# A change to a kernel

A Trainium2 kernel in raw Bass. Each change is traced through the code before it is run; then its result is given, and at the end why.

## The inputs

From the reference program:

~~~python
kernel_name = 'mk_seq_preln_d1_jaxref_r2_18dd4c'
_drawn_inputs = setup_inputs
def setup_inputs(seed: int=0):
    np.random.seed(seed)
    _w = jnp.asarray
    def _L0_attn_setup():
        import jax, jax.numpy as jnp
        import numpy as np
        N_HEADS = 16
        WINDOW = 128
        def _sliding_window_bias(seq_len: int) -> jnp.ndarray:
            i = jnp.arange(seq_len)[:, None]
            j = jnp.arange(seq_len)[None, :]
            allowed = jnp.abs(i - j) <= WINDOW
            return jnp.where(allowed, 0.0, -jnp.inf).astype(jnp.float32)
        key = jax.random.key(seed)
        ks = jax.random.split(key, 6)
        B, S, D = (2, 1024, 512)
        std = 0.02
        x = jax.random.normal(ks[0], (B, S, D), dtype=jnp.float32)
        wq = jax.random.normal(ks[1], (D, D), dtype=jnp.float32) * std
        wk = jax.random.normal(ks[2], (D, D), dtype=jnp.float32) * std
        wv = jax.random.normal(ks[3], (D, D), dtype=jnp.float32) * std
        wo = jax.random.normal(ks[4], (D, D), dtype=jnp.float32) * std
        bq = jnp.zeros((D,), jnp.float32)
        bk = jnp.zeros((D,), jnp.float32)
        bv = jnp.zeros((D,), jnp.float32)
        bo = jnp.zeros((D,), jnp.float32)
        return {'x': x, 'wq': wq, 'bq': bq, 'wk': wk, 'bk': bk, 'wv': wv, 'bv': bv, 'wo': wo, 'bo': bo}
    _L0_attn_in = _L0_attn_setup()
    def _L0_ffn_setup():
        import jax, jax.numpy as jnp
        import numpy as np
        IN_FEATURES = 512
        OUT_FEATURES = 512
        B, S = (8, 2048)
        key = jax.random.key(seed)
        kx, kw = jax.random.split(key)
        x = jax.random.normal(kx, (B, S, IN_FEATURES), dtype=jnp.float32)
        weight = jax.random.normal(kw, (OUT_FEATURES, IN_FEATURES), dtype=jnp.float32) * 0.1
        bias = jnp.zeros((OUT_FEATURES,), dtype=jnp.float32)
        return {'x': x, 'weight': weight, 'bias': bias}
    _L0_ffn_in = _L0_ffn_setup()
    _d = {'L0_attn_x': _L0_attn_in['x'], 'L0_attn_wq': _L0_attn_in['wq'], 'L0_attn_bq': _L0_attn_in['bq'], 'L0_attn_wk': _L0_attn_in['wk'], 'L0_attn_bk': _L0_attn_in['bk'], 'L0_attn_wv': _L0_attn_in['wv'], 'L0_attn_bv': _L0_attn_in['bv'], 'L0_attn_wo': _L0_attn_in['wo'], 'L0_attn_bo': _L0_attn_in['bo'], 'L0_ffn_weight': _L0_ffn_in['weight'], 'L0_ffn_bias': _L0_ffn_in['bias']}
    _x0 = _d['L0_attn_x']
    _d['L0_attn_x'] = jax.random.normal(jax.random.fold_in(jax.random.key(seed), 1), (4, 2048, 512), dtype=_x0.dtype)
    del _x0
    return _d
def setup_inputs(seed=0):
    import zlib
    import numpy as np
    out = dict(_drawn_inputs(seed))
    spreads = {'L0_attn_bq': (0.0, 0.8),
     'L0_attn_bk': (0.0, 0.8),
     'L0_attn_bv': (0.0, 0.1),
     'L0_attn_bo': (0.0, 0.1),
     'L0_ffn_bias': (0.0, 0.1)}
    factors = {'L0_attn_wq': 7.621, 'L0_attn_wk': 7.45, 'L0_attn_wv': 3.438}
    for name, (base, spread) in spreads.items():
        noise = np.random.default_rng([zlib.crc32(name.encode()), seed]).standard_normal(out[name].shape)
        drawn = base * np.exp(spread * noise) if base else spread * noise
        out[name] = jnp.asarray(drawn.astype(out[name].dtype))
    for name, factor in factors.items():
        out[name] = (out[name] * factor).astype(out[name].dtype)
    return out
~~~

## The kernel

This version passes the check below. Parts that the changes do not touch are left out, as marked.

~~~python
from contextlib import ExitStack
import concourse.bass as bass
from concourse import mybir
F32 = mybir.dt.float32
F32R = mybir.dt.float32r
BF16 = mybir.dt.bfloat16
ALU = mybir.AluOpType
ACT = mybir.ActivationFunctionType
AX_X = mybir.AxisListType.X
P = 128
BATCH, SEQ, D = 4, 2048, 512
HEADS = 16
DH = D // HEADS
SCALE = DH ** -0.5
EPS = 1e-5
KT = D // P
GROUPS = D // P
HG = P // DH
ROWS = BATCH * SEQ
BLOCKS = ROWS // P
CB = 4
CHUNKS = BLOCKS // CB
CHUNK = CB * P
SLOTS = CB * GROUPS
# ... lines 25 to 37 stand in the diff
        for u in PLAN[s]:
            kind, i = u[0], int(u[1:] or 0)
            if kind == "O" and first and s < GROUPS:
                continue
# ... lines 42 to 47 stand in the diff
HI_FULL = sum(k in WITH_HI for _, k, _ in FULL)
def preln_block_kernel(nc, x, wq, bq, wk, bk, wv, bv, wo, bo, wf, bf, out):
    rows = x.rearrange("b s d -> (b s) d")
    x_blocks = rows.rearrange("(t p) d -> p t d", p=P)
    out_blocks = out.rearrange("b s d -> (b s) d").rearrange("(t p) d -> p t d", p=P)
    ctx = ExitStack()
    with ctx:
        def sb(name, shape, dt):
            return ctx.enter_context(nc.sbuf_tensor(name, shape, dt))
        def sem(name):
            return ctx.enter_context(nc.semaphore(name))
        w_hi = {m: sb(f"w{m}_hi", [P, KT, D], F32R) for m in "qkvo"}
        w_lo = {m: sb(f"w{m}_lo", [P, KT, D], F32R) for m in "qkvo"}
        ternary = sb("ternary", [P, KT, D], BF16)
# ... lines 62 to 68 left out
        probs = sb("probs", [P, 2 * HG, WIN], F32)
        PT_W = HG * WIN + P
        probs_t = sb("probs_t", [P, 2, PT_W], F32)
# ... lines 72 to 74 left out
        x_in = sb("x_in", [P, CB, D], F32)
# ... lines 76 to 78 left out
        bias_f = sb("bias_f", [P, D], F32)
        bias_q = sb("bias_q", [P, GROUPS], F32)
        bias_k = sb("bias_k", [P, GROUPS], F32)
        ident = sb("ident", [P, P], F32)
# ... lines 83 to 89 left out
        row_sum = sb("row_sum", [P, 2 * HG], F32)
        inv_sum = sb("inv_sum", [P, 2, HG], F32)
        spread = sb("spread", [P, 2, HG, DH], F32)
# ... lines 93 to 99 stand in the diff
        rstd1 = sb("rstd1", [P, BLOCKS + 1], F32)
        q_scale = sb("q_scale", [P, BLOCKS + 1], F32)
        peak = sb("peak", [P, 2, BLOCKS + 1], F32)
        banks = [ctx.enter_context(nc.psum_tensor(f"bank{i}", [P, 512], F32)) for i in range(8)]
        scores = banks[0:4]
# ... lines 105 to 110 stand in the diff
        consts = sem("consts")
# ... lines 112 to 118 stand in the diff
        eps_done = sem("eps_done")
        rstd_done = sem("rstd_done")
        normed = sem("normed")
# ... lines 122 to 126 left out
        turned = sem("turned")
        out_even = sem("out_even")
        out_odd = sem("out_odd")
        pv_done = sem("pv_done")
# ... lines 131 to 133 left out
        unit_done = sem("unit_done")
        unit_high = sem("unit_high")
        unit_free = sem("unit_free")
        res_loaded = [sem(f"res_loaded{i}") for i in range(2)]
        res_ready = sem("res_ready")
        x1_bn = sem("x1_bn")
# ... lines 140 to 149 stand in the diff
        y_biased = sem("y_biased")
        y_turned = sem("y_turned")
# ... lines 152 to 158 stand in the diff
            eng.sem_inc(held)
        UNIT0 = len(HEAD_START) - 1
        HI0 = sum(u[0] in WITH_HI for u in HEAD_START)
        def units(c, first, last):
            lst, hi = [], 0
            base = UNIT0 + c * len(FULL) + (1 if first else 0)
# ... lines 165 to 170 left out
        def steps(eng, step):
            step(0, 0, True, False, None)
            step(1, 1, False, False, None)
            with eng.Fori(0, (CHUNKS - 4) // 2) as pair:
                step(pair * 2 + 2, 0, False, False, pair)
                step(pair * 2 + 3, 1, False, False, pair)
            step(CHUNKS - 2, 0, False, False, None)
# ... lines 178 to 188 stand in the diff
        y_bank_m = [scores[2 + i] for i in range(2)]
        def previous_out(c, first, last, q):
            if q > 0:
                if first and q == 1:
# ... lines 193 to 202 left out
        def _(sp):
            def load_x(c):
                sp.dma_start(x_in[:, :, :], x_blocks[:, bass.ds(c * CB, CB), :]).then_inc(x_loaded, 16)
# ... lines 206 to 215 stand in the diff
                        sp.dma_start(bias_k[:, :], bk.rearrange("(t p) -> p t", p=P)).then_inc(b_loaded, 16)
                    for dst, src in ((bias_v, bv), (bias_o, bo), (bias_f, bf)):
                        sp.dma_start(dst[:, :], src.partition_broadcast(P)).then_inc(b_loaded, 16)
# ... lines 219 to 224 stand in the diff
            def step(c, half, first, last, pair):
                us = units(c, first, last)
                for s, kind, i, u, _ in us:
# ... lines 228 to 235 stand in the diff
                        b = c * CB - 1 + q
                        store_x1(b, parity, u)
                        if not (first and q == 1):
                            sp.wait_ge(x1_stored[1 - parity], half_count(b, 1 - parity))
                        sp.wait_ge(x1_done, count(b))
                        load_res(b + 1, 1 - parity)
            def half_count(b, parity):
                if isinstance(b, int):
                    return 8 * (b + 1 if parity == 0 else b)
                return b * 8 + (8 if parity == 0 else 0)
            steps(sp, step)
# ... lines 247 to 267 stand in the diff
            def made(ins):
# ... lines 269 to 285 stand in the diff
                                         fill=MASKED, base=0, pattern=[[-1, P]], channel_multiplier=1))
            pool.wait_ge(consts, n_const)
            made(nc.gpsimd.tensor_copy(mask_first[:, :], mask[:, :]))
            made(nc.gpsimd.tensor_copy(mask_last[:, :], mask[:, :]))
            made(nc.gpsimd.tensor_copy(prev_kinds[:, 0, :], mask[:, 0:P]))
# ... lines 291 to 312 stand in the diff
                nc.gpsimd.tensor_tensor(att_lo[:, :, :], att[:, parity, :, :], att_hi[:, :, :].bitcast(F32),
                                        ALU.subtract).then_inc(att_low, 1)
            def repeat(n, parity):
                pool.wait_ge(inv_done, n + 1)
                pool.wait_ge(turned, count((n - 1) * HG))
# ... lines 318 to 320 left out
            def step(c, half, first, last, pair):
                for s in range(SLOTS):
# ... lines 323 to 325 left out
                    if s % GROUPS == 1 and not (first and q == 0):
                        b = c * CB - 1 + q
                        low(b, (q + 1) % 2, previous_out(c, first, last, q))
# ... lines 329 to 362 stand in the diff
                                   pj[:, :].rearrange("p (t r) -> p t r", t=KT)).then_inc(unit_high, 1)
                elif kind == "Q":
                    nc.scalar.activation(q_hi[:, i, :], pj[:, :], ACT.Identity, bias=bias_q[:, i:i + 1]).then_inc(unit_high, 1)
# ... lines 366 to 376 stand in the diff
                    act.wait_ge(pv_done, count(n - 1))
                nc.scalar.copy(probs_t[:, parity, h * WIN:(h + 1) * WIN], t_bank[0][:, 0:WIN]).then_inc(out_even, 1)
            def slot(n, parity, has_previous, early):
# ... lines 380 to 417 left out
        def _(dve):
            n_bn = 0
            def block_stats(i, k):
                nc.vector.bn_stats(bn[:, i % 2, :], x_in[:, i, :]).then_inc(bn_done, 1)
                dve.wait_ge(bn_done, k * CB + i + 1)
                hold(dve)
                nc.vector.bn_aggr(ln_stat[:, i, :], bn[:, i % 2, :]).then_inc(stat_done, 1)
            def norm(i, k):
                nc.vector.tensor_scalar(x_in[:, i, :], x_in[:, i, :], ln_stat[:, i, 0:1], ln_rstd[:, i:i + 1],
                                        ALU.subtract, ALU.mult).then_inc(normed, 1)
# ... lines 428 to 464 stand in the diff
                    nc.vector.tensor_tensor(cols, pj[:, :].rearrange("p (t r) -> p t r", t=KT),
                                            xt_hi[:, :, i * P:(i + 1) * P].bitcast(F32), ALU.subtract).then_inc(unit_free, 1)
                elif kind in "QK":
                    dve.wait_ge(unit_high, hi + 1)
                    hi_t, lo_t, bias = (q_hi, q_lo, bias_q) if kind == "Q" else (k_hi, k_lo, bias_k)
                    cols = slice(0, CHUNK) if kind == "Q" else slice(half * CHUNK, (half + 1) * CHUNK)
                    nc.vector.scalar_tensor_tensor(out=lo_t[:, i, cols], in0=pj[:, :], scalar=bias[:, i:i + 1],
                                                   in1=hi_t[:, i, cols].bitcast(F32), op0=ALU.add,
                                                   op1=ALU.subtract).then_inc(unit_free, 1)
# ... lines 474 to 479 stand in the diff
                dve.wait_ge(unit_done, u + 1)
                dve.wait_ge(res_ready, b + 1)
                hold(dve)
                nc.vector.tensor_tensor_reduce(out=x_res[:, parity, :], in0=pj[:, :], in1=x_res[:, parity, :], scale=1.0,
                                               scalar=-FAR, op0=ALU.add, op1=ALU.max,
                                               accum_out=stat[:, 2:3]).then_inc(unit_free, 1)
                dve.wait_ge(unit_free, u + 1)
                nc.vector.bn_stats(bn[:, parity, :], x_res[:, parity, :]).then_inc(x1_bn, 1)
                nc.vector.tensor_reduce(stat[:, 3:4], x_res[:, parity, :], AX_X, ALU.min).then_inc(x1_bn, 1)
# ... lines 489 to 501 stand in the diff
            dve.wait_ge(rstd_done, 2)
            for i in range(CB):
                norm(i, 1)
            def copy_odd(n, parity, h):
                dve.wait_ge(turned, n * HG + h + 1)
                if h == 1:
                    dve.wait_ge(pv_done, count(n - 1))
# ... lines 509 to 528 left out
            def step(c, half, first, last, pair):
# ... lines 530 to 538 left out
                for s in range(SLOTS):
# ... lines 540 to 557 left out
                    maximum(n, parity, 3, m)
                    no_more = isinstance(c, int) and c + 2 >= CHUNKS
                    if 8 <= s < 12 and not no_more:
# ... lines 561 to 566 stand in the diff
                        elif t == s and kind != "X":
                            finish(kind, i, u, hi_no, 1 - half)
                    if s >= 12 and not no_more:
                        if s == 12:
                            dve.wait_ge(rstd_done, c + 3)
# ... lines 572 to 575 left out
                lo = 1 if first else 0
                nc.vector.tensor_copy(stats[:, bass.ds(c * CB + lo, CB - lo), :],
                                      x1_stat[:, half, lo:CB, :]).then_inc(stat_kept, 1)
# ... lines 579 to 584 left out
            copy_odd(last_slot, 1, 3)
            normalise(last_slot, 1, GROUPS - 1, 1)
            finish_out(0, 0, BLOCKS - 1, UNIT0 + (CHUNKS - 1) * len(FULL) + len(step_units(False, True)))
# ... lines 588 to 594 stand in the diff
            nc.vector.tensor_tensor(peak[:, 0, 1:], peak[:, 0, 1:], peak[:, 1, 1:], ALU.max).then_inc(tail, 1)
            dve.wait_ge(tail, 3)
# ... lines 597 to 603 stand in the diff
            nc.vector.tensor_tensor(small[:, 8:9], small[:, 1:2], small[:, 6:7], ALU.mult).then_inc(tail, 1)
# ... lines 605 to 655 stand in the diff
                        last = nc.tensor.transpose(pj[:, t * P:(t + 1) * P], x_in[:, i, t * P:(t + 1) * P], ident[:, :])
                elif kind in "QK":
                    hi, lo = w_hi[kind.lower()], w_lo[kind.lower()]
                    cols = slice(i * P, (i + 1) * P)
                    last = product(pj[:, :], lambda t: hi[:, t, cols], lambda t: lo[:, t, cols],
                                   lambda t: xt_hi[:, t, :], lambda t: xt_lo[:, t, :])
                elif kind == "V":
                    cols = slice(i * P, (i + 1) * P)
                    last = product(pj[:, :], lambda t: xt_hi[:, t, cols], lambda t: xt_lo[:, t, cols],
                                   lambda t: w_hi["v"][:, t, :], lambda t: w_lo["v"][:, t, :])
                elif kind == "O":
# ... lines 667 to 675 stand in the diff
                pieces = []
                for at, k in enumerate(slots):
                    if pieces and pieces[-1][1] == k * P:
# ... lines 679 to 682 left out
            def score(n, q, g, half):
                _, pieces = window(q, half)
                rows_q = slice(q * P, (q + 1) * P)
                for k, (a, b) in enumerate(((q_hi, k_hi), (q_lo, k_hi), (q_hi, k_lo))):
                    for h in range(HG):
# ... lines 688 to 690 left out
                        for j, (lo, hi, at) in enumerate(pieces):
                            last = nc.tensor.matmul(scores[h][:, at:at + hi - lo], a[part, g, rows_q], b[part, g, lo:hi],
# ... lines 693 to 696 left out
            def turn(n, parity, h):
# ... lines 698 to 702 left out
                for j in range(3):
                    last = nc.tensor.transpose(t_bank[h % 2][:, j * P:(j + 1) * P],
                                               probs[:, parity * HG + h, j * P:(j + 1) * P], ident[:, :])
                if h == HG - 1:
                    pe.wait_ge(spread_done, n + 1)
                    last = nc.tensor.transpose(t_bank[1][:, WIN:WIN + P],
# ... lines 709 to 753 left out
            def turn_ints(b, j):
                pe.wait_ge(y_int, b + 1)
                pe.wait_ge(y_copied, count(b - 1))
                for t in range(KT):
                    last = nc.tensor.transpose(y_bank_t[j][:, t * P:(t + 1) * P], int_rows[:, j, t * P:(t + 1) * P],
                                               ident_b[:, :])
                last.then_inc(y_turned, 1)
            def multiply(b, j):
                pe.wait_ge(y_copied, b + 1)
                pe.wait_ge(y_done, count(b - 1))
                for t in range(KT):
                    last = nc.tensor.matmul(y_bank_m[j][:, :], int_cols[:, j, t * P:(t + 1) * P], ternary[:, t, :],
# ... lines 766 to 774 left out
                multiply(t * 2, 0)
                turn_ints(t * 2 + 2, 0)
                multiply(t * 2 + 1, 1)
# ... lines 778 to 784 stand in the diff
def kernel(**inputs):
    import numpy as _np
    import concourse.bacc as _bacc
# ... lines 788 to 791 left out
    for name in _INS:
        a = _np.ascontiguousarray(inputs[name])
        arrays[f"in_{name}_dram"] = a
        args.append(nc.dram_tensor(f"in_{name}_dram", a.shape, _mybir.dt.from_np(a.dtype), kind="ExternalInput").ap())
    shape, dtype = _OUT
    args.append(nc.dram_tensor("out_0_dram", shape, _mybir.dt.from_np(_np.dtype(dtype)), kind="ExternalOutput").ap())
# ... lines 798 to 800 left out
~~~

## The check

Each version is built for the chip and then run in the instruction-level simulator with its race detector on. The run must end, and the outputs must be finite and agree with the reference within bounds. A version can fail by a data race, a semaphore race, a deadlock, NaN or inf, wrong values, a read of memory that it has not written, or a refusal by the build. The simulator fills memory that was never written with NaN and refuses most reads of bytes that still belong to an earlier tile. The race detector takes semaphore waits and drains, with what follows from them, as order. Queue order serves between TensorE's matmuls and transposes, except in the row-tile case below; on another engine it does not order a compute instruction's write after an earlier compute instruction's read, whatever the distance. It also counts as data races, when nothing orders them, two engines on one PSUM bank and 32-partition quadrant, reads included; two matmuls from different row tiles of one tiling mode into one bank and quadrant; and two Pool instructions in which different Q7 cores both read or both write the same 16 partitions, the cores being counted from each operand's start partition. A wait on an engine's compute instruction covers its earlier compute instructions. Most reads of SBUF or PSUM bytes last written under another tensor's name are refused, padding included.

## Change 1, to the kernel above

~~~diff
--- before.py
+++ after.py
@@ -25,13 +25,19 @@
 RING = 2 * CB
 WIN = 3 * P
 SEQ_CHUNKS = SEQ // CHUNK
+PAIRS = 4
+YR = 2 * PAIRS
+AHEAD = 3
 MASKED = -1e30
 FAR = 3e38
 ROUND = 1.5 * 2.0 ** 23
 QMAX, QMIN = 127.0, -128.0
 PLAN = {0: ["Q2"], 1: ["Q3"], 2: ["X0", "O"], 3: ["X1", "V0"], 4: ["X2", "V1"], 5: ["X3", "K0"], 6: ["O"],
         7: ["K1"], 8: ["K2"], 9: ["K3"], 10: ["O"], 11: ["V2"], 12: ["V3"], 13: ["Q0"], 14: ["O"], 15: ["Q1"]}
-HEAD_START = ["X0", "X1", "X2", "X3", "K0", "K1", "K2", "K3", "V0", "V1", "V2", "V3", "Q0", "Q1"]
+HEAD = ["wk", "wv", "X0", "X1", "X2", "X3", "wq", "K0", "K1", "K2", "K3", "wo", "V0", "V1", "V2", "V3", "Q0", "Q1"]
+HEAD_START = [name for name in HEAD if name[0] != "w"]
+WEIGHTS = [name[1] for name in HEAD if name[0] == "w"]
+LAST_PLAN = {9: "W0", 11: "W1", 12: "W2", 13: "W3"}
 def step_units(first, last):
     out = []
     for s in range(SLOTS):
@@ -42,6 +48,8 @@
             if last and not (kind == "O" or (kind == "Q" and i >= 2)):
                 continue
             out.append((s, kind, i))
+        if last and s in LAST_PLAN:
+            out.append((s, "W", int(LAST_PLAN[s][1:])))
     return out
 FULL = step_units(False, False)
 WITH_HI = "XKQ"
@@ -93,7 +101,8 @@
         bn = sb("bn", [P, 2, 6], F32)
         ln_stat = sb("ln_stat", [P, CB, 2], F32)
         ln_rstd = sb("ln_rstd", [P, CB], F32)
-        minus_half = sb("minus_half", [P, BLOCKS + 1], F32)
+        minus_half = sb("minus_half", [P, CB], F32)
+        epsilon = sb("epsilon", [P, CB], F32)
         x1_stat = sb("x1_stat", [P, 2, CB, 4], F32)
         stats = sb("stats", [P, BLOCKS + 1, 4], F32)
         small = sb("small", [P, 16], F32)
@@ -105,6 +114,7 @@
         t_bank = banks[4:6]
         o_bank = banks[6]
         pj = banks[7]
+        head_bank = [banks[7], banks[6], banks[5], banks[4]]
         w_loaded = [sem(f"w_loaded{i}") for i in range(2)]
         b_loaded = sem("b_loaded")
         held = sem("held")
@@ -112,7 +122,10 @@
         w_turned = sem("w_turned")
         w_high = sem("w_high")
         w_split = sem("w_split")
-        w_abs = sem("w_abs")
+        wf_loaded = sem("wf_loaded")
+        w_sums = sem("w_sums")
+        w_scale = sem("w_scale")
+        w_below = sem("w_below")
         x_loaded = sem("x_loaded")
         bn_done = sem("bn_done")
         stat_done = sem("stat_done")
@@ -140,10 +153,12 @@
         x1_done = sem("x1_done")
         x1_stored = [sem(f"x1_stored{i}") for i in range(2)]
         stat_kept = sem("stat_kept")
+        x1_var = sem("x1_var")
+        x1_rstd = sem("x1_rstd")
         masks_set = sem("masks_set")
         tail = sem("tail")
         tail_pool = sem("tail_pool")
-        y_loaded = [sem(f"y_loaded{i}") for i in range(4)]
+        y_loaded = [sem(f"y_loaded{i}") for i in range(PAIRS)]
         y_shift = sem("y_shift")
         y_round = sem("y_round")
         y_int = sem("y_int")
@@ -152,7 +167,7 @@
         y_copied = sem("y_copied")
         y_mm = sem("y_mm")
         y_done = sem("y_done")
-        y_stored = [sem(f"y_stored{i}") for i in range(4)]
+        y_stored = [sem(f"y_stored{i}") for i in range(PAIRS)]
         def count(value):
             return max(value, 0) if isinstance(value, int) else value
         def hold(eng):
@@ -178,11 +193,15 @@
             step(CHUNKS - 1, 1, False, True, None)
         stage = [probs[:, :, :].rearrange("p a b -> p (a b)")[:, 0:KT * D].rearrange("p (t n) -> p t n", t=KT),
                  probs_t[:, :, :].rearrange("p a b -> p (a b)")[:, 0:KT * D].rearrange("p (t n) -> p t n", t=KT)]
-        weights = [("q", wq), ("k", wk), ("v", wv), ("o", wo), ("f", wf)]
+        weights = {"q": wq, "k": wk, "v": wv, "o": wo}
         NW = len(weights)
-        y_in = x_in
-        y_t = [probs[:, :, :].rearrange("p a b -> p (a b)")[:, i * D:(i + 1) * D] for i in range(2)]
-        y_base = [probs_t[:, :, :].rearrange("p a b -> p (a b)")[:, i * D:(i + 1) * D] for i in range(4)]
+        wf_stage = x_in
+        flat_probs = probs[:, :, :].rearrange("p a b -> p (a b)")[:, 0:CB * D].rearrange("p (b n) -> p b n", b=CB)
+        y_in_pair = [t[:, i:i + 2, :] for t in (x_in, flat_probs) for i in range(0, CB, 2)]
+        y_in = [y_in_pair[i // 2][:, i % 2, :] for i in range(YR)]
+        y_t = [probs_t[:, :, :].rearrange("p a b -> p (a b)")[:, i * D:(i + 1) * D] for i in range(4)]
+        y_base_pair = [v[:, 2 * i:2 * i + 2, :] for i in range(PAIRS)]
+        y_base = [v[:, i, :] for i in range(YR)]
         int_rows, int_cols = (att[:, i, :, :].rearrange("p g r -> p (g r)").bitcast(BF16).rearrange("p (i n) -> p i n", i=2)
                               for i in range(2))
         y_bank_t = [scores[i][:, 0:D // 2].bitcast(BF16) for i in range(2)]
@@ -206,10 +225,10 @@
             def load_res(b, parity):
                 sp.dma_start(x_res[:, parity, :], x_blocks[:, bass.ds(b, 1), :]).then_inc(res_loaded[parity], 16)
             load_x(0)
-            for i, (_, w) in enumerate(weights):
+            for i, m in enumerate(WEIGHTS):
                 if i >= 2:
-                    sp.wait_ge(w_turned, count(KT * (i - 1)))
-                sp.dma_start(stage[i % 2], w.rearrange("(t p) n -> p t n", p=P)).then_inc(w_loaded[i % 2], 16)
+                    sp.wait_ge(w_turned, KT * (i - 1))
+                sp.dma_start(stage[i % 2], weights[m].rearrange("(t p) n -> p t n", p=P)).then_inc(w_loaded[i % 2], 16)
                 if i == 0:
                     with nc.allow_non_contiguous_dma(reason="four columns of biases"):
                         sp.dma_start(bias_q[:, :], bq.rearrange("(t p) -> p t", p=P)).then_inc(b_loaded, 16)
@@ -219,6 +238,8 @@
             load_res(0, 0)
             sp.wait_ge(unit_done, CB)
             load_x(1)
+            def load_y(p, i):
+                sp.dma_start(y_in_pair[i], out_blocks[:, bass.ds(p * 2, 2), :]).then_inc(y_loaded[i], 16)
             def store_x1(b, parity, done):
                 sp.wait_ge(unit_free, done + 1)
                 sp.dma_start(out_blocks[:, bass.ds(b, 1), :], x_res[:, parity, :]).then_inc(x1_stored[parity], 16)
@@ -228,8 +249,13 @@
                     if kind == "X" and i == CB - 1:
                         sp.wait_ge(unit_done, u + 1)
                         if isinstance(c, int) and c + 2 >= CHUNKS:
-                            continue
-                        load_x(c + 2)
+                            sp.dma_start(wf_stage[:, :, :], wf.rearrange("(t p) n -> p t n", p=P)).then_inc(wf_loaded, 16)
+                        else:
+                            load_x(c + 2)
+                    if kind == "W" and i == KT - 1:
+                        sp.wait_ge(unit_done, u + 1)
+                        load_y(0, 0)
+                        load_y(1, 1)
                     if kind == "O":
                         q = s // GROUPS
                         parity = (q + 1) % 2
@@ -247,21 +273,20 @@
             store_x1(BLOCKS - 1, 1, UNIT0 + (CHUNKS - 1) * len(FULL) + len(step_units(False, True)))
             sp.wait_ge(x1_stored[0], 16 * BLOCKS // 2)
             sp.wait_ge(x1_stored[1], 16 * BLOCKS // 2)
-            def load_y(b, i):
-                sp.dma_start(y_in[:, i, :], out_blocks[:, bass.ds(b, 1), :]).then_inc(y_loaded[i], 16)
-            def store_y(b, i):
-                sp.wait_ge(y_done, b + 1)
-                sp.dma_start(out_blocks[:, bass.ds(b, 1), :], y_base[i]).then_inc(y_stored[i], 16)
-            for i in range(CB):
-                load_y(i, i)
-            with sp.Fori(0, BLOCKS // CB - 1) as t:
-                for i in range(CB):
-                    store_y(t * CB + i, i)
-                    load_y(t * CB + CB + i, i)
-            for i in range(CB):
-                store_y(BLOCKS - CB + i, i)
-            for i in range(CB):
-                sp.wait_ge(y_stored[i], 16 * (BLOCKS // CB))
+            sp.wait_ge(turned, BLOCKS * HEADS)
+            load_y(2, 2)
+            load_y(3, 3)
+            def store_y(p, i):
+                sp.wait_ge(y_done, p * 2 + 2)
+                sp.dma_start(out_blocks[:, bass.ds(p * 2, 2), :], y_base_pair[i]).then_inc(y_stored[i], 16)
+            with sp.Fori(0, BLOCKS // YR - 1) as t:
+                for i in range(PAIRS):
+                    store_y(t * PAIRS + i, i)
+                    load_y(t * PAIRS + PAIRS + i, i)
+            for i in range(PAIRS):
+                store_y(BLOCKS // 2 - PAIRS + i, i)
+            for i in range(PAIRS):
+                sp.wait_ge(y_stored[i], 16 * (BLOCKS // YR))
         @block.gpsimd
         def _(pool):
             n_const = 0
@@ -269,17 +294,29 @@
                 nonlocal n_const
                 n_const += 1
                 ins.then_inc(consts, 1)
+            def rstd(k):
+                pool.wait_ge(stat_done, (k + 1) * CB)
+                hold(pool)
+                nc.gpsimd.tensor_scalar(ln_stat[:, :, 1], ln_stat[:, :, 1], EPS, None, ALU.add).then_inc(eps_done, 1)
+                pool.wait_ge(eps_done, k + 1)
+                nc.gpsimd.tensor_tensor(ln_rstd[:, :], ln_stat[:, :, 1], minus_half[:, :],
+                                        ALU.pow).then_inc(rstd_done, 1)
             made(nc.gpsimd.memset(ident[:, :], 0.0))
+            pool.wait_ge(consts, n_const)
+            made(nc.gpsimd.affine_select(out=ident[:, :], in_=ident[:, :], compare_op=ALU.not_equal, fill=1.0,
+                                         base=0, pattern=[[-1, P]], channel_multiplier=1))
+            assert n_const == N_IDENT
+            made(nc.gpsimd.memset(minus_half[:, :], -0.5))
+            made(nc.gpsimd.memset(epsilon[:, :], EPS))
+            pool.wait_ge(consts, n_const)
+            rstd(0)
             made(nc.gpsimd.memset(mask[:, :], 0.0))
-            made(nc.gpsimd.memset(minus_half[:, :], -0.5))
             made(nc.gpsimd.memset(prev_kinds[:, :, :], MASKED))
             made(nc.gpsimd.memset(next_kinds[:, :, :], MASKED))
             made(nc.gpsimd.memset(k_hi[:, :, (RING - 1) * P:RING * P].bitcast(F32), 0.0))
             made(nc.gpsimd.memset(k_lo[:, :, (RING - 1) * P:RING * P].bitcast(F32), 0.0))
             made(nc.gpsimd.memset(v[:, RING - 1, :], 0.0))
             pool.wait_ge(consts, n_const)
-            made(nc.gpsimd.affine_select(out=ident[:, :], in_=ident[:, :], compare_op=ALU.not_equal, fill=1.0,
-                                         base=0, pattern=[[-1, P]], channel_multiplier=1))
             made(nc.gpsimd.affine_select(out=mask[:, 0:P], in_=mask[:, 0:P], compare_op=ALU.is_ge, fill=MASKED,
                                          base=0, pattern=[[1, P]], channel_multiplier=-1))
             made(nc.gpsimd.affine_select(out=mask[:, 2 * P:WIN], in_=mask[:, 2 * P:WIN], compare_op=ALU.is_ge,
@@ -291,22 +328,19 @@
             made(nc.gpsimd.tensor_copy(next_kinds[:, 0, :], mask[:, 2 * P:WIN]))
             made(nc.gpsimd.tensor_copy(ident_b[:, :], ident[:, :]))
             assert n_const == N_CONST
-            def rstd(k):
-                pool.wait_ge(stat_done, (k + 1) * CB)
-                hold(pool)
-                nc.gpsimd.tensor_scalar(ln_stat[:, :, 1], ln_stat[:, :, 1], EPS, None, ALU.add).then_inc(eps_done, 1)
-                pool.wait_ge(eps_done, k + 1)
-                nc.gpsimd.tensor_tensor(ln_rstd[:, :], ln_stat[:, :, 1], minus_half[:, 0:CB],
-                                        ALU.pow).then_inc(rstd_done, 1)
             def residual(b, parity):
                 pool.wait_ge(res_loaded[parity], (b + 2 - parity) * 8 if isinstance(b, int) else b * 8 + (16 - 8 * parity))
                 nc.gpsimd.tensor_tensor(x_res[:, parity, :], x_res[:, parity, :], bias_o[:, :],
                                         ALU.add).then_inc(res_ready, 1)
-            rstd(0)
-            pool.wait_ge(w_abs, 1)
-            nc.gpsimd.partition_all_reduce(small[:, 1:2], small[:, 0:1], P, bass.bass_isa.ReduceOp.add).then_inc(w_abs, 1)
             rstd(1)
             pool.wait_ge(b_loaded, 5 * 16)
+            def x1_power(k, lo, n):
+                e = bass.ds(k * CB + lo, n)
+                pool.wait_ge(stat_kept, k + 1)
+                hold(pool)
+                nc.gpsimd.tensor_tensor(peak[:, 0, e], stats[:, e, 1], epsilon[:, 0:n], ALU.add).then_inc(x1_var, 1)
+                pool.wait_ge(x1_var, k + 1)
+                nc.gpsimd.tensor_tensor(rstd1[:, e], peak[:, 0, e], minus_half[:, 0:n], ALU.pow).then_inc(x1_rstd, 1)
             def low(b, parity, u_before):
                 pool.wait_ge(att_high, b + 1)
                 pool.wait_ge(unit_done, u_before)
@@ -329,34 +363,41 @@
                     if s % GROUPS == 0:
                         if not (first and q == 0):
                             residual(c * CB - 1 + q, (q + 1) % 2)
+                    if s == 3 and not first:
+                        x1_power(c - 1, *((1, CB - 1) if isinstance(c, int) and c == 1 else (0, CB)))
+                    if last and s == 7:
+                        pool.wait_ge(w_sums, 1)
+                        nc.gpsimd.partition_all_reduce(small[:, 1:2], small[:, 0:1], P,
+                                                       bass.bass_isa.ReduceOp.add).then_inc(w_sums, 1)
                     if s == 12 and not (isinstance(c, int) and c + 2 >= CHUNKS):
                         rstd(c + 2)
             steps(pool, step)
             repeat(BLOCKS * GROUPS - 1, 1)
             residual(BLOCKS - 1, 1)
             low(BLOCKS - 1, 1, previous_out(CHUNKS, False, True, 0))
-            pool.wait_ge(stat_kept, CHUNKS + 1)
-            nc.gpsimd.tensor_scalar(peak[:, 0, 1:], stats[:, 1:, 1], EPS, None, ALU.add).then_inc(tail_pool, 1)
-            pool.wait_ge(tail_pool, 1)
-            nc.gpsimd.tensor_tensor(rstd1[:, 1:], peak[:, 0, 1:], minus_half[:, 1:], ALU.pow).then_inc(tail_pool, 1)
-            pool.wait_ge(tail, 5)
-            nc.gpsimd.partition_all_reduce(small[:, 5:6], small[:, 4:5], P, bass.bass_isa.ReduceOp.max).then_inc(tail_pool, 1)
+            x1_power(CHUNKS - 1, 0, CB)
             def biased(i, t):
                 pool.wait_ge(y_loaded[i], t * 16 + 16)
                 pool.wait_ge(y_stored[i], t * 16)
-                nc.gpsimd.tensor_tensor(y_base[i], y_in[:, i, :], bias_f[:, :], ALU.add).then_inc(y_biased, 1)
-            for i in range(CB):
-                biased(i, 0)
-            with pool.Fori(1, BLOCKS // CB) as t:
-                for i in range(CB):
+                nc.gpsimd.tensor_tensor(y_base_pair[i], y_in_pair[i], bias_f[:, :].unsqueeze(1).to_broadcast([P, 2, D]),
+                                        ALU.add).then_inc(y_biased, 1)
+            pool.wait_ge(pv_done, BLOCKS * GROUPS)
+            pool.wait_ge(y_loaded[0], 16)
+            nc.gpsimd.tensor_tensor(y_base_pair[0], y_in_pair[0], bias_f[:, :].unsqueeze(1).to_broadcast([P, 2, D]),
+                                    ALU.add).then_inc(y_biased, 1)
+            x1_power(CHUNKS, 0, 1)
+            pool.wait_ge(tail, 5)
+            nc.gpsimd.partition_all_reduce(small[:, 5:6], small[:, 4:5], P, bass.bass_isa.ReduceOp.max).then_inc(tail_pool, 1)
+            for i in range(1, PAIRS):
+                pool.wait_ge(y_loaded[i], 16)
+                nc.gpsimd.tensor_tensor(y_base_pair[i], y_in_pair[i], bias_f[:, :].unsqueeze(1).to_broadcast([P, 2, D]),
+                                        ALU.add).then_inc(y_biased, 1)
+            with pool.Fori(1, BLOCKS // YR) as t:
+                for i in range(PAIRS):
                     biased(i, t)
         @block.scalar
         def _(act):
-            for r in range(KT * (NW - 1)):
-                m, t = "qkvo"[r // KT], r % KT
-                act.wait_ge(w_turned, r + 1)
-                nc.scalar.copy(w_hi[m][:, t, :], scores[r % 4][:, :]).then_inc(w_high, 1)
-            def high(kind, i, u, half):
+            def high(kind, i, u, half, pj=pj):
                 act.wait_ge(unit_done, u + 1)
                 if kind == "X":
                     nc.scalar.copy(xt_hi[:, :, i * P:(i + 1) * P],
@@ -366,11 +407,20 @@
                 elif kind == "K":
                     nc.scalar.activation(k_hi[:, i, half * CHUNK:(half + 1) * CHUNK], pj[:, :], ACT.Identity,
                                          bias=bias_k[:, i:i + 1]).then_inc(unit_high, 1)
-            act.wait_ge(b_loaded, 5 * 16)
+            r = u = 0
+            for name in HEAD:
+                if name[0] == "w":
+                    for t in range(KT):
+                        act.wait_ge(w_turned, r + 1)
+                        nc.scalar.copy(w_hi[name[1]][:, t, :], scores[r % 4][:, :]).then_inc(w_high, 1)
+                        r += 1
+                    continue
+                if name == "K0":
+                    act.wait_ge(b_loaded, 5 * 16)
+                if name[0] in WITH_HI:
+                    high(name[0], int(name[1:]), u, 0, head_bank[u % 4])
+                u += 1
             act.wait_ge(consts, N_CONST)
-            for u, name in enumerate(HEAD_START):
-                if name[0] in WITH_HI:
-                    high(name[0], int(name[1:]), u, 0)
             def copy_even(n, parity, h):
                 act.wait_ge(turned, n * HG + h + 1)
                 if h == 0:
@@ -428,37 +478,7 @@
             dve.wait_ge(x_loaded, 16)
             for i in range(CB):
                 block_stats(i, 0)
-            for r in range(KT * (NW - 1)):
-                m, t = "qkvo"[r // KT], r % KT
-                dve.wait_ge(w_high, r + 1)
-                nc.vector.tensor_tensor(w_lo[m][:, t, :], scores[r % 4][:, :], w_hi[m][:, t, :].bitcast(F32),
-                                        ALU.subtract).then_inc(w_split, 1)
-                if r == 1:
-                    dve.wait_ge(rstd_done, 1)
-                    for i in range(CB):
-                        norm(i, 0)
-            wf_stage = stage[(NW - 1) % 2]
-            dve.wait_ge(w_loaded[(NW - 1) % 2], 16 * ((NW - 1) // 2 + 1))
-            nc.vector.tensor_reduce(small[:, 0:1], wf_stage.rearrange("p t n -> p (t n)"), AX_X, ALU.add,
-                                    apply_absolute_value=True).then_inc(w_abs, 1)
-            dve.wait_ge(w_abs, 2)
-            nc.vector.tensor_scalar(small[:, 1:2], small[:, 1:2], 1.0 / (D * D), None, ALU.mult).then_inc(w_abs, 1)
-            dve.wait_ge(w_abs, 3)
-            nc.vector.tensor_scalar(small[:, 2:3], small[:, 1:2], 0.5, None, ALU.mult).then_inc(w_abs, 1)
-            nc.vector.tensor_scalar(small[:, 3:4], small[:, 1:2], -0.5, None, ALU.mult).then_inc(w_abs, 1)
-            dve.wait_ge(w_abs, 5)
-            for t in range(KT):
-                r = KT * (NW - 1) + t
-                dve.wait_ge(w_turned, r + 1)
-                nc.vector.tensor_scalar(int_rows[:, 0, :], scores[r % 4][:, :], small[:, 2:3], None,
-                                        ALU.is_gt).then_inc(w_abs, 1)
-                nc.vector.tensor_scalar(int_rows[:, 1, :], scores[r % 4][:, :], small[:, 3:4], None,
-                                        ALU.is_lt).then_inc(w_split, 1)
-                dve.wait_ge(w_split, r + 1)
-                nc.vector.tensor_tensor(ternary[:, t, :], int_rows[:, 0, :], int_rows[:, 1, :],
-                                        ALU.subtract).then_inc(w_abs, 1)
-                dve.wait_ge(w_abs, 5 + 2 * (t + 1))
-            def finish(kind, i, u, hi, half):
+            def finish(kind, i, u, hi, half, pj=pj):
                 if kind == "X":
                     dve.wait_ge(unit_high, hi + 1)
                     cols = xt_lo[:, :, i * P:(i + 1) * P]
@@ -474,6 +494,24 @@
                 elif kind == "V":
                     dve.wait_ge(unit_done, u + 1)
                     nc.vector.tensor_tensor(v[:, half * CB + i, :], pj[:, :], bias_v[:, :], ALU.add).then_inc(unit_free, 1)
+                elif kind == "W":
+                    dve.wait_ge(unit_done, u + 1)
+                    nc.vector.tensor_scalar(ternary[:, i, :], pj[:, :], small[:, 3:4], None, ALU.is_lt).then_inc(w_below, 1)
+                    dve.wait_ge(w_below, i + 1)
+                    nc.vector.scalar_tensor_tensor(out=ternary[:, i, :], in0=pj[:, :], scalar=small[:, 2:3],
+                                                   in1=ternary[:, i, :], op0=ALU.is_gt,
+                                                   op1=ALU.subtract).then_inc(unit_free, 1)
+            def weight_sums():
+                dve.wait_ge(wf_loaded, 16)
+                nc.vector.tensor_reduce(small[:, 0:1], wf_stage[:, :, :].rearrange("p t n -> p (t n)"), AX_X, ALU.add,
+                                        apply_absolute_value=True).then_inc(w_sums, 1)
+            def weight_scale():
+                dve.wait_ge(w_sums, 2)
+                nc.vector.tensor_scalar(small[:, 1:2], small[:, 1:2], 1.0 / (D * D), None, ALU.mult).then_inc(w_scale, 1)
+                dve.wait_ge(w_scale, 1)
+                nc.vector.tensor_scalar(small[:, 2:3], small[:, 1:2], 0.5, None, ALU.mult).then_inc(w_scale, 1)
+                nc.vector.tensor_scalar(small[:, 3:4], small[:, 1:2], -0.5, None, ALU.mult).then_inc(w_scale, 1)
+                dve.wait_ge(w_scale, 3)
             def finish_out(q, half, b, u):
                 parity = (q + 1) % 2
                 stat = x1_stat[:, half, q, :]
@@ -489,13 +527,26 @@
                 dve.wait_ge(x1_bn, 2 * b + 1 if isinstance(b, int) else b * 2 + 1)
                 hold(dve)
                 nc.vector.bn_aggr(stat[:, 0:2], bn[:, parity, :]).then_inc(x1_done, 1)
-            dve.wait_ge(b_loaded, 5 * 16)
-            dve.wait_ge(consts, N_CONST)
-            hi = 0
-            for u, name in enumerate(HEAD_START):
-                finish(name[0], int(name[1:]), u, hi, 0)
+            r = u = hi = 0
+            for name in HEAD:
+                if name[0] == "w":
+                    for t in range(KT):
+                        dve.wait_ge(w_high, r + 1)
+                        nc.vector.tensor_tensor(w_lo[name[1]][:, t, :], scores[r % 4][:, :],
+                                                w_hi[name[1]][:, t, :].bitcast(F32), ALU.subtract).then_inc(w_split, 1)
+                        r += 1
+                        if r == 2:
+                            dve.wait_ge(rstd_done, 1)
+                            for i in range(CB):
+                                norm(i, 0)
+                    continue
+                if name == "K0":
+                    dve.wait_ge(b_loaded, 5 * 16)
+                    dve.wait_ge(consts, N_CONST)
+                finish(name[0], int(name[1:]), u, hi, 0, head_bank[u % 4])
                 hi += name[0] in WITH_HI
-                if u == 5:
+                u += 1
+                if name == "K2":
                     dve.wait_ge(x_loaded, 2 * 16)
                     for i in range(CB):
                         block_stats(i, 1)
@@ -561,6 +612,10 @@
                         if s == 8:
                             dve.wait_ge(x_loaded, 16 * 3 + 16 * c if isinstance(c, int) else c * 16 + 48)
                         block_stats(s - 8, c + 2)
+                    if last and s == 6:
+                        weight_sums()
+                    if last and s == 8:
+                        weight_scale()
                     for t, kind, i, u, hi_no in us:
                         if t == s and kind == "O":
                             finish_out(q, half, c * CB - 1 + q, u)
@@ -588,7 +643,7 @@
             dve.wait_ge(x1_done, BLOCKS)
             nc.vector.tensor_copy(stats[:, BLOCKS, :], x1_stat[:, 0, 0, :]).then_inc(stat_kept, 1)
             dve.wait_ge(stat_kept, CHUNKS + 1)
-            dve.wait_ge(tail_pool, 2)
+            dve.wait_ge(x1_rstd, CHUNKS + 1)
             nc.vector.tensor_tensor(peak[:, 0, 1:], stats[:, 1:, 2], stats[:, 1:, 0], ALU.subtract).then_inc(tail, 1)
             nc.vector.tensor_tensor(peak[:, 1, 1:], stats[:, 1:, 0], stats[:, 1:, 3], ALU.subtract).then_inc(tail, 1)
             dve.wait_ge(tail, 2)
@@ -597,7 +652,7 @@
             nc.vector.tensor_tensor(peak[:, 1, 1:], peak[:, 0, 1:], rstd1[:, 1:], ALU.mult).then_inc(tail, 1)
             dve.wait_ge(tail, 4)
             nc.vector.tensor_reduce(small[:, 4:5], peak[:, 1, 1:], AX_X, ALU.max).then_inc(tail, 1)
-            dve.wait_ge(tail_pool, 3)
+            dve.wait_ge(tail_pool, 1)
             nc.vector.tensor_scalar(small[:, 6:7], small[:, 5:6], 1.0 / QMAX, None, ALU.mult).then_inc(tail, 1)
             dve.wait_ge(tail, 6)
             nc.vector.reciprocal(small[:, 7:8], small[:, 6:7]).then_inc(tail, 1)
@@ -605,51 +660,67 @@
             dve.wait_ge(tail, 8)
             nc.vector.tensor_scalar(q_scale[:, 1:], rstd1[:, 1:], small[:, 7:8], None, ALU.mult).then_inc(tail, 1)
             dve.wait_ge(tail, 9)
-            def quantise(b, i, t):
-                j = i % 2
-                dve.wait_ge(y_loaded[i], (t + 1) * 16)
-                nc.vector.tensor_scalar(y_t[j], y_in[:, i, :], stats[:, bass.ds(b + 1, 1), 0], q_scale[:, bass.ds(b + 1, 1)],
+            def shift(b, i, t):
+                dve.wait_ge(y_loaded[i // 2], (t + 1) * 16)
+                dve.wait_ge(y_int, count(b - 3))
+                nc.vector.tensor_scalar(y_t[i % 4], y_in[i], stats[:, bass.ds(b + 1, 1), 0], q_scale[:, bass.ds(b + 1, 1)],
                                         ALU.subtract, ALU.mult).then_inc(y_shift, 1)
+            def round_up(b, i):
                 dve.wait_ge(y_shift, b + 1)
-                nc.vector.tensor_scalar(y_t[j], y_t[j], QMAX, ROUND, ALU.min, ALU.add).then_inc(y_round, 1)
+                nc.vector.tensor_scalar(y_t[i % 4], y_t[i % 4], QMAX, ROUND, ALU.min, ALU.add).then_inc(y_round, 1)
+            def integer(b, i):
                 dve.wait_ge(y_round, b + 1)
                 dve.wait_ge(y_turned, count(b - 1))
-                nc.vector.tensor_scalar(int_rows[:, j, :], y_t[j], ROUND, QMIN, ALU.subtract, ALU.max).then_inc(y_int, 1)
-            def result(b, i):
+                nc.vector.tensor_scalar(int_rows[:, i % 2, :], y_t[i % 4], ROUND, QMIN,
+                                        ALU.subtract, ALU.max).then_inc(y_int, 1)
+            def result(b, pair, i):
                 dve.wait_ge(y_mm, b + 1)
-                dve.wait_ge(y_biased, b + 1)
+                dve.wait_ge(y_biased, pair + 1)
                 nc.vector.scalar_tensor_tensor(out=y_base[i], in0=y_bank_m[i % 2][:, :], scalar=small[:, 8:9],
                                                in1=y_base[i], op0=ALU.mult, op1=ALU.add).then_inc(y_done, 1)
-            for b in range(2):
-                quantise(b, b, 0)
-            with dve.Fori(0, BLOCKS // CB - 1) as t:
-                for i in range(CB):
-                    result(t * CB + i, i)
-                    quantise(t * CB + i + 2, (i + 2) % CB, t + (i + 2) // CB)
-            for b in range(BLOCKS - CB, BLOCKS):
-                result(b, b % CB)
-                if b + 2 < BLOCKS:
-                    quantise(b + 2, (b + 2) % CB, (b + 2) // CB)
+            shift(0, 0, 0)
+            round_up(0, 0)
+            for b in range(AHEAD):
+                shift(b + 1, b + 1, 0)
+                integer(b, b)
+                round_up(b + 1, b + 1)
+            with dve.Fori(0, BLOCKS // YR - 1) as t:
+                for i in range(YR):
+                    b, i1, i2 = t * YR + i, i + AHEAD, i + AHEAD + 1
+                    shift(b + AHEAD + 1, i2 % YR, t + i2 // YR)
+                    integer(b + AHEAD, i1 % YR)
+                    result(b, t * PAIRS + i // 2, i)
+                    round_up(b + AHEAD + 1, i2 % YR)
+            for b in range(BLOCKS - YR, BLOCKS):
+                b1, b2 = b + AHEAD, b + AHEAD + 1
+                if b2 < BLOCKS:
+                    shift(b2, b2 % YR, b2 // YR)
+                if b1 < BLOCKS:
+                    integer(b1, b1 % YR)
+                result(b, b // 2, b % YR)
+                if b2 < BLOCKS:
+                    round_up(b2, b2 % YR)
         @block.tensor
         def _(pe):
-            pe.wait_ge(consts, N_CONST)
-            for r in range(KT * NW):
-                i, t = r // KT, r % KT
-                if t == 0:
-                    pe.wait_ge(w_loaded[i % 2], 16 * (i // 2 + 1))
-                pe.wait_ge(w_split, count(r - 3))
-                for o in range(KT):
-                    last = nc.tensor.transpose(scores[r % 4][:, o * P:(o + 1) * P],
-                                               stage[i % 2][:, o, t * P:(t + 1) * P], ident[:, :])
-                last.then_inc(w_turned, 1)
+            pe.wait_ge(consts, N_IDENT)
+            def turn_weight(first_r):
+                for r in range(first_r, first_r + KT):
+                    i, t = r // KT, r % KT
+                    if t == 0:
+                        pe.wait_ge(w_loaded[i % 2], 16 * (i // 2 + 1))
+                    pe.wait_ge(w_split, count(r - 3))
+                    for o in range(KT):
+                        last = nc.tensor.transpose(scores[r % 4][:, o * P:(o + 1) * P],
+                                                   stage[i % 2][:, o, t * P:(t + 1) * P], ident[:, :])
+                    last.then_inc(w_turned, 1)
             def product(dst, stat_hi, stat_lo, mov_hi, mov_lo):
                 for t in range(KT):
                     nc.tensor.matmul(dst, stat_hi(t), mov_hi(t), start=(t == 0), stop=False)
                     nc.tensor.matmul(dst, stat_hi(t), mov_lo(t), start=False, stop=False)
                     last = nc.tensor.matmul(dst, stat_lo(t), mov_hi(t), start=False, stop=(t == KT - 1))
                 return last
-            def unit(kind, i, u, b, chunk):
-                pe.wait_ge(unit_free, u)
+            def unit(kind, i, u, b, chunk, pj=pj, freed=None):
+                pe.wait_ge(unit_free, u if freed is None else freed)
                 if kind == "X":
                     pe.wait_ge(normed, chunk * CB + i + 1)
                     for t in range(KT):
@@ -667,9 +738,22 @@
                     pe.wait_ge(att_low, b + 1)
                     last = product(pj[:, :], lambda t: att_hi[:, t, :], lambda t: att_lo[:, t, :],
                                    lambda t: w_hi["o"][:, t, :], lambda t: w_lo["o"][:, t, :])
+                elif kind == "W":
+                    pe.wait_ge(wf_loaded, 16)
+                    for o in range(KT):
+                        last = nc.tensor.transpose(pj[:, o * P:(o + 1) * P], wf_stage[:, o, i * P:(i + 1) * P], ident[:, :])
                 last.then_inc(unit_done, 1)
-            for u, name in enumerate(HEAD_START):
-                unit(name[0], int(name[1:]), u, None, 0)
+            r = u = 0
+            for name in HEAD:
+                if name[0] == "w":
+                    turn_weight(r)
+                    r += KT
+                    continue
+                if name[1:] == "0" and name[0] != "X":
+                    pe.wait_ge(w_split, KT * (WEIGHTS.index(name[0].lower()) + 1))
+                unit(name[0], int(name[1:]), u, None, 0, head_bank[u % 4],
+                     count(u - 3) if name[0] == "X" else max(u - 3, CB))
+                u += 1
             pe.wait_ge(unit_free, len(HEAD_START))
             def window(q, half):
                 slots = [(half * CB + q + d) % RING for d in (-1, 0, 1)]
@@ -778,7 +862,8 @@
             turn_ints(BLOCKS - 1, 1)
             multiply(BLOCKS - 2, 0)
             multiply(BLOCKS - 1, 1)
-N_CONST = 16
+N_CONST = 17
+N_IDENT = 2
 _INS = ["L0_attn_x", "L0_attn_wq", "L0_attn_bq", "L0_attn_wk", "L0_attn_bk", "L0_attn_wv", "L0_attn_bv",
         "L0_attn_wo", "L0_attn_bo", "L0_ffn_weight", "L0_ffn_bias"]
 _OUT = ((BATCH, SEQ, D), "float32")
~~~

### Trace

1. Hunks in order.
 - Constants: PAIRS=4, YR=8, AHEAD=3; HEAD interleaves weights and units, LAST_PLAN adds W0..W3.
 - Buffers: `minus_half` shrinks to [P,CB], `epsilon` is new. `head_bank` is banks 7,6,5,4.
 - Semaphores: `wf_loaded`, `w_sums`, `w_scale`, `w_below`, `x1_var` and `x1_rstd` are added, `w_abs` goes.
 - Aliases: wf goes to `x_in`; y_in is `x_in` plus flat probs, y_t is `probs_t`, y_base is `v`.
 - SP: weight order, wf load, early y loads, paired stores.
 - Pool: constants reordered, rstd(0) early, `x1_power`, all-reduce at s=7, paired bias.
 - ACT, DVE, PE: head loops over HEAD. DVE and PE gain kind W; the DVE tail pipeline is deeper. N_CONST=17, N_IDENT=2.

2. Do the constant counts agree? ident memset and select give 2, minus_half and epsilon 4, then mask, prev_kinds, next_kinds, k_hi, k_lo and v give 10. Two mask selects make 12, five copies 17. Both asserts hold. PE now waits only for 2, yet later reads `ident_b` and the zeroed ring slots. DVE waits `consts, N_CONST` at K0, and PE's `pe.wait_ge(unit_free, len(HEAD_START))` inherits that.

3. Weight staging. WEIGHTS is k,v,q,o. SP loads q into stage 0 after w_turned 4 and o into stage 1 after 8. PE turns r=0..3, 4..7, then X0..X3, 8..11, K, 12..15, V, Q. Each turn waits w_split r-3, which frees bank r%4 from r-4. Does X wait on something later? DVE runs norm(·,0) after the second split, needing rstd_done 1; Pool's rstd(0) precedes the mask work and needs only four stats. No cycle. K0, V0 and Q0 wait w_split 4, 8 and 12. For O, w_lo["o"] precedes DVE's Q1 finish, so unit_free 14 covers it.

4. Head banks. u=0..3 wait 0 and take banks 7,6,5,4. u=4..7 wait unit_free 4, which also completes xt_lo. u=8 waits 5, freeing u=4's bank 7; u=13 waits 10, freeing u=9's. ACT reads a bank first and DVE waits unit_high, so the two never share it unordered. PE waits 14 before these banks become t_bank, o_bank and pj.

5. `block_stats(i, 1)` now follows K2. It overwrites ln_stat, read by norm(·,0). DVE has since waited on unit_high for X units whose PE work waited for normed 4, so the write follows the reads. load_x(1) waits unit_done 4.

6. wf in `x_in`. At c=14, X3 (s=5) has transposed chunk 15; SP then loads wf. `no_more` stops stats and norm there. At c=15 no X unit runs. DVE reads wf at s=6 after wf_loaded 16. Pool at s=7 waits w_sums 1 and reduces to small[:,1:2]; DVE waits 2 at s=8. Could these lock? Pool's earlier work at s=7 is a repeat for the previous slot, as the final `repeat(BLOCKS * GROUPS - 1, 1)` after the loop suggests; DVE produced its inv by then. The exact call lies in left-out lines, but nothing printed makes a loop.

7. W units. Last-step order is Q2,Q3,O,O,W0,O,W1,W2,W3,O: length 10 with O still last, so each use of `len(step_units(False, True))` names the right unit. The body of `previous_out` is left out in part. DVE finish W0 at s=9 reads PSUM pj and small[:,3:4], written before w_scale 3. It waits w_below i+1, then forms (w > half) - (w < -half) over bf16 ternary: one PSUM tensor input, one SBUF tensor input, SBUF output. PE's transposes give in-features on partitions and out-features on columns, as multiply needs. PE reads ternary only after y_int from DVE.

8. Early y loads. After W3's unit_done SP overwrites x_in with pairs 0 and 1. PE waited unit_free of W2, which covers DVE's weight_sums read. The out rows 0..3 were stored and their half counts passed long before. Pairs 2 and 3 enter probs after turned 1024 = 64*16, all transposes from probs. Does probs have 2048 floats? It has 8*384=3072; probs_t has 2*1664=3328.

9. `v` as y_base. Pool waits pv_done 256, the last PE reads, before writing pair 0; later Pool writes follow it. The broadcast bias is [P,2,D] against [P,2,D], all SBUF, as Pool requires. y_t in probs_t is written by DVE in the tail, after finish_out(63) waited the last O, whose inputs depend on every pv.

10. x1_power ranges. Step c stores indices 4c..4c+3 (1..3 at c=0). Step 1 handles k=0 with (1,3); step 2 handles k=1 at 4..7; step 15 handles k=14; afterwards k=15 covers 60..63 and k=16 covers 64. stat_kept k+1 exists each time and reaches 17. DVE waits x1_rstd 17 before overwriting peak, so neither NaN nor a race arises. tail 5 follows the max reduce, tail_pool 1 the all-reduce. Pool computes k=16 before it waits tail 5: no deadlock.

11. DVE tail pipeline. Prologue: shift0, round0, shift1, int0, round1, shift2, int1, round2, shift3, int2, round3. Trip b=0: shift4 waits y_int 1, so y_t[0] is free; int3 waits y_turned 2, so int_rows[1] is free; result0; round4. Can PE supply turn 1 before result 0? The printed loop body puts multiply(0) before turn_ints(2); the prologue is left out, but the pattern places turns 0 and 1 first. In steady state int(b+3) needs turn b+1, which follows multiply(b-1), which needs y_done b-2. Met.

12. Reload. At t=0,i=4, shift8 waits y_loaded[0] 32. SP issued it after store_y(0,0) on y_done 2, while DVE has done results 0..3. i=6 needs pair 1, y_done 4, met. The reload overwrites y_in after result, which waited y_biased, so Pool's read is done. Pool's biased(i,t) waits y_stored 16t before rewriting v. The last Fori trip t=6 loads pairs 28..31; the final stores are 28..31; y_stored ends at 128. The final DVE loop 56..63 shifts 60..63 with wait 128 = 8*16, reached by eight loads.

13. int_rows alias att[:,0]. What orders DVE's writes there? DVE writes after waiting the last O's unit_done, and PE waited att_low 64, which follows Pool's reads and ACT's att_high. Closed by `pe.wait_ge(att_low, b + 1)`.

14. Weighing. No printed line breaks an order, count or size. The riskiest access is the early load of y into x_in while the attention phase still runs; SP's `sp.wait_ge(unit_done, u + 1)` at W3 closes it. Remaining doubt sits in left-out lines: `previous_out`, PE's placement of W units, and the ACT tail. Forecast: passes.

Verdict before the run: it passes the check (chance of passing: 85 in 100).

### Result

The version passed the check.

## Why change 1 passed

A near version failed with a data race:

~~~text
RaceCondition: Single-core race (core 0)
WRITE(probs_t) without proper synchronization with prior op READ(probs_t) which is DVE instruction #3914, but this WRITE is only synchronized with DVE instructions through #3913.
Prior Instruction I-7282 : DVE TensorScalarPtr wait:S[y_turned]>=0 out=[dt.bfloat16@att_set:[[2048, 128], [1, 512]]] in=[dt.float32@probs_t_set:[[3328, 128], [1, 512]], 12582912, -128] op0=AluOpType.subtract reverse0=False op1=AluOpType.max reverse1=False apply_transpose=False is_tensor_scalar_addr=False is_scalar_tensor_tensor=False is_tensor_tensor_scan=False negate_second_output=False  update:S[y_int]++1
[cut]
~~~

From that version to this one:

~~~diff
--- before.py
+++ after.py
@@ -200,5 +200,5 @@
         y_in_pair = [t[:, i:i + 2, :] for t in (x_in, flat_probs) for i in range(0, CB, 2)]
         y_in = [y_in_pair[i // 2][:, i % 2, :] for i in range(YR)]
-        y_t = [probs_t[:, :, :].rearrange("p a b -> p (a b)")[:, i * D:(i + 1) * D] for i in range(2)]
+        y_t = [probs_t[:, :, :].rearrange("p a b -> p (a b)")[:, i * D:(i + 1) * D] for i in range(4)]
         y_base_pair = [v[:, 2 * i:2 * i + 2, :] for i in range(PAIRS)]
         y_base = [v[:, i, :] for i in range(YR)]
@@ -663,13 +663,14 @@
             def shift(b, i, t):
                 dve.wait_ge(y_loaded[i // 2], (t + 1) * 16)
-                nc.vector.tensor_scalar(y_t[i % 2], y_in[i], stats[:, bass.ds(b + 1, 1), 0], q_scale[:, bass.ds(b + 1, 1)],
+                dve.wait_ge(y_int, count(b - 3))
+                nc.vector.tensor_scalar(y_t[i % 4], y_in[i], stats[:, bass.ds(b + 1, 1), 0], q_scale[:, bass.ds(b + 1, 1)],
                                         ALU.subtract, ALU.mult).then_inc(y_shift, 1)
             def round_up(b, i):
                 dve.wait_ge(y_shift, b + 1)
-                nc.vector.tensor_scalar(y_t[i % 2], y_t[i % 2], QMAX, ROUND, ALU.min, ALU.add).then_inc(y_round, 1)
+                nc.vector.tensor_scalar(y_t[i % 4], y_t[i % 4], QMAX, ROUND, ALU.min, ALU.add).then_inc(y_round, 1)
             def integer(b, i):
                 dve.wait_ge(y_round, b + 1)
                 dve.wait_ge(y_turned, count(b - 1))
-                nc.vector.tensor_scalar(int_rows[:, i % 2, :], y_t[i % 2], ROUND, QMIN,
+                nc.vector.tensor_scalar(int_rows[:, i % 2, :], y_t[i % 4], ROUND, QMIN,
                                         ALU.subtract, ALU.max).then_inc(y_int, 1)
             def result(b, pair, i):
~~~

The easiest place to break is the reuse of `y_t` inside `probs_t`. With four slots, `shift(b)` writes `y_t[b % 4]`, last read by `integer(b - 4)`. That read raises `y_int` to b-3, and `dve.wait_ge(y_int, count(b - 3))` waits for exactly that. The first real case is `shift(4)`, which waits for 1 before rewriting slot 0. The wait does not stall for ever, because `integer(b - 4)` is issued earlier on the same queue.

The near version had two slots and no such wait. Its order was `shift(1)`, `integer(0)`, `round_up(1)`, `shift(2)`. `round_up(1)` waits for `y_shift` 2, which covers work through `shift(1)` only. `shift(2)` then writes slot 0, which `integer(0)` read. The message fits: the read is DVE #3914, a subtract/max into `att` with `y_turned` at 0, and the write is ordered only through #3913, likely `shift(1)`. The writer is not named; `shift(2)` is likely.

The deciding rule is the checker's, stated with the check and shown by the message: on VectorE, queue order does not order a write after an earlier read. The Trainium skill calls that queue strict FIFO and measures stale reads after writes, not this case. Whether the near version would harm a chip is not run.

The trace in hindsight. The forecast was right. Step 11 decided it: "shift4 waits y_int 1, so y_t[0] is free" closes the hazard that the near version shows. Step 14 ranked the early load of y into `x_in` as riskiest instead; `sp.wait_ge(unit_done, u + 1)` does order that load.

Step 6 rested on a left-out repeat call, step 7 on part of `previous_out`, and step 11 on the left-out start of the PE tail, inferred from the loop body. The pass settles those three doubts, and the ACT tail, for the simulator only.

To carry over. When a VectorE pipeline is deepened over a ring of scratch slots, check for each rewrite that a wait reaches the last instruction that read that slot or a later compute instruction of the same engine, or that a drain orders the two. A wait on a stage issued before that read does not cover it.
